# A change to a kernel

A Trainium2 kernel in raw Bass. Each change is traced through the code before it is run; then its result is given, and at the end why.

## The inputs

From the reference program:

~~~python
kernel_name = 'mk_pixart_seq_d2_seqx_r4_8d52cf'
~~~

The reference program's inputs, by name, type and shape:

~~~text
x: float32 [2, 1024, 256]
ctx_1024: float32 [2, 154, 256]
cond_1024: float32 [2, 256]
L0_xcond_Wq: float32 [256, 256]
L0_xcond_bq: float32 [256]
L0_xcond_Wkv: float32 [256, 512]
L0_xcond_bkv: float32 [512]
L0_xcond_Wp: float32 [256, 256]
L0_xcond_bp: float32 [256]
L0_xcond_Wss_q: float32 [256, 512]
L0_xcond_bss_q: float32 [512]
L0_xcond_Wss_kv: float32 [256, 512]
L0_xcond_bss_kv: float32 [512]
L1_xcond_ln_gamma: float32 [256]
L1_xcond_ln_beta: float32 [256]
L1_xcond_Wq: float32 [256, 256]
L1_xcond_Wk: float32 [256, 256]
L1_xcond_Wv: float32 [256, 256]
L1_xcond_router_W: float32 [768, 3]
L1_xcond_router_b: float32 [3]
L1_xcond_e_w1: float32 [3, 768, 512]
L1_xcond_e_b1: float32 [3, 512]
L1_xcond_e_w2: float32 [3, 512, 256]
L1_xcond_e_b2: float32 [3, 256]
L1_xcond_gate_w1: float32 [768, 256]
L1_xcond_gate_b1: float32 [256]
L1_xcond_gate_w2: float32 [256, 256]
L1_xcond_gate_b2: float32 [256]
L1_xcond_out_w: float32 [256, 256]
L1_xcond_out_b: float32 [256]
~~~

## The kernel

This version passes the check below. Parts that the changes do not touch are left out, as marked.

~~~python
from contextlib import ExitStack
import numpy as np
import concourse.bass as bass
from concourse import mybir
F32 = mybir.dt.float32
F32R = mybir.dt.float32r
I32 = mybir.dt.int32
ALU = mybir.AluOpType
ACT = mybir.ActivationFunctionType
AXX = mybir.AxisListType.X
P = 128
B, LQ, D = 2, 1024, 256
LK = 154
NH, DH = 16, 16
KC = D // P
CT = 512
NC = B * LQ // CT
CPB = NC // B
TJ = CT // P
GH = 4
NG = NH // GH
NU = NG + 1
GR = NC * NG
KP = 160
KT = LK - P
E, RH = 3, 512
HB = E * RH // P
GB = D // P
# ... lines 29 to 31 left out
EPS = 1e-5
TAIL3 = 96
SM = {}
# ... lines 35 to 40 left out
SMW = _at
SHAPES = {
# ... lines 43 to 50 left out
def build(nc, dram, out):
    ctx = ExitStack()
    with ctx:
        def sem(name):
            return ctx.enter_context(nc.semaphore(name))
        def sb(name, shape, dt=F32, where=ctx):
            return where.enter_context(nc.sbuf_tensor(name, list(shape), dt))
        pair = ctx.enter_context(nc.psum_tensor("pair", [P, 2, 512], F32))
        bank = [ctx.enter_context(nc.psum_tensor(f"bank{i}", [P, 512], F32)) for i in range(6)]
        B_S, B_P, B_ST, B_U, B_TOK = [pair[:, i, :] for i in range(2)], bank[0:2], bank[2:4], bank[4], bank[5]
        B_Y, B_G, B_SC, B_H, B_F = B_S, bank[0], bank[1], bank[2:4], bank[4:6]
        K_BANK = [B_ST[0], B_ST[1], B_P[0], B_P[1]]
        V_BANK = [B_U, B_TOK, B_S[0], B_S[1]]
        M_BANK = [B_TOK] * 4 + [(B_H[0], B_H[1], B_G)[n % 3] for n in range(8)]
        x = sb("x_sb", (P, NC * TJ, D))
        small = sb("small_sb", (P, SMW))
        ident = sb("ident_sb", (P, P))
        negI = sb("negI", (P, P), F32R)
        w1h = sb("w1h", (P, KC, W1N), F32R)
        w1l = sb("w1l", (P, KC, W1N), F32R)
        pre0 = ExitStack()
        ctxt = sb("ctx_sb", (P, 3, D), F32, pre0)
        vtf = sb("vtf", (P, D), F32, pre0)
        bv = sb("bv_sb", (P, D), F32, pre0)
# ... lines 75 to 87 left out
        rs = sb("rs", (P, 3, TJ + 3))
        def sm(name, i=0, n=1):
            return small[:, SM[name][0] + i:SM[name][0] + i + n]
        ops = ExitStack()
# ... lines 92 to 106 left out
        KAW, KBW = GH * LK + P, GH * P + P
        keys_ = sb("keys", (P, B, NG, KAW + KBW), F32R, l0)
# ... lines 109 to 111 left out
        wqh = sb("wqh", (P, KC, NG, P), F32R, l0)
        wql = sb("wql", (P, KC, NG, P), F32R, l0)
        ssc = sb("ssc", (P, 8, B), F32, l0)
# ... lines 115 to 123 left out
        wss = sb("wss_sb", (P, KC, 8, P), F32, pre)
        wk = sb("wk_sb", (P, KC, NG, P), F32, pre)
        wv = sb("wv_sb", (P, KC, D), F32, pre)
        wq = sb("wq_sb", (P, KC, NG, P), F32, pre)
# ... lines 128 to 137 left out
        csilu = sb("csilu", (P, KC, B), F32, l0)
# ... lines 139 to 159 left out
        lg = sb("lg", (P, TJ, E), F32, l1)
        lw = sb("lw", (P, TJ, E), F32, l1)
        lx = sb("lx", (P, TJ), F32, l1)
        le = sb("le", (P, TJ, E), F32, l1)
        pr = sb("pr", (P, 2, TJ, E), F32, l1)
        nx1 = sb("nx1", (P, 2, KC, CT), F32R, l1)
        nx = (nx0, nx1)
        hid = sb("hid", (P, 2, 4, CT), F32, l1)
        l1.close()
        ld = {n: sem(f"ld_{n}") for n in SHAPES if n not in ("x", "w1n", "w1a", "ew2T")}
        ld_x = [sem(f"ld_x{c}") for c in range(NC)]
        NW1 = W1N // 256
        PE_PIECES = [("w1a", i) for i in range(4)] + [("ew2T", i) for i in range(3)]
        ld_a, ld_b = [sem(f"ld_piece{i}") for i in range(7)], [sem(f"ld_w1n{i}") for i in range(NW1)]
        stored = sem("stored")
        silu_d, ss_mm, ss_r = sem("silu_done"), sem("ss_mm"), sem("ss_ready")
        zeroed, neg_r, wq_r = sem("zeroed"), sem("neg_ready"), sem("wq_split")
        cl_r, cl_t, xkv_r, x4_r, ones_r = sem("ctx_ln"), sem("ctx_t"), sem("xkv_ready"), sem("xkv4_ready"), sem("ones_ready")
        k_mm, kh_r, kg_r, v_mm, v_r, ka_r, kb_r = sem("k_mm"), sem("kh_ready"), sem("kg_ready"), sem("v_mm"), sem("v_ready"), sem("ka_ready"), sem("kb_ready")
        prep_mm, prep_r, w1_r = sem("prep_mm"), sem("prep_ready"), sem("w1_split")
        ln_r, ln_t, xf_r, xh_r, xl_r = sem("ln_ready"), sem("ln_taken"), sem("xf_ready"), sem("xh_ready"), sem("xl_ready")
# ... lines 181 to 193 left out
        OPS = [("pk", 0), ("pk", 1), ("kq", 0), ("kq", 1), ("v", 0), ("v", 1), ("mr", 0), ("mr", 1), ("b2", 0), ("b2", 1), ("cr",)]
        PREP = OPS + [("anchor", i) for i in range(4)] + [("w2", i, hf) for i in range(3) for hf in range(2)]
        PI = {t: n for n, t in enumerate(PREP)}
        def tile_steps(n):
            return ("uz", n), ("zt", n), ("wp", n)
        def l0_steps():
            yield ("proj", 0)
            for q in range(TJ):
                yield ("rows", 0, q)
            yield ("proj", 1)
            yield ("shift", 0)
            prep = 0
            for g in range(GR):
                c, gi = divmod(g, NG)
                n, m = g + 1, g + 2
                fill = [()] * 6
                first = list(front1(0))
                if c > 0 and gi < 2:
                    fill = [(s,) for t in (0, 1) for s in tile_steps(TJ * (c - 1) + 2 * gi + t)]
# ... lines 213 to 261 left out
        MP = [(b, i) for b in (0, None, 1) for i in range(4)]
        NM0 = 4
        def m_hi(n):
            return n + 1 + min(max(n - 3, 0), 4)
# ... lines 266 to 285 left out
        def between_steps():
            first = iter(list(front1(0))[7:])
            tail = [s for j in range(TJ) for s in tile_steps(TJ * (NC - 1) + j)]
            for n in range(len(tail)):
                yield tail[n]
                if n < len(MP) - NM0:
                    yield ("m", NM0 + n)
                yield from next(first, ())
        def l1_steps():
            for c in range(NC):
                take = front1(c + 1) if c + 1 < NC else iter(())
                experts = iter([("expert", c, e, j) for e in (0, 1) for j in range(TJ)])
                for i, m in enumerate(HORD):
                    yield ("hidden", c, m)
                    if 2 <= i < 6:
                        yield ("gate", TJ * c + i - 2)
                    if i < 4:
                        if c:
                            yield ("expert", c - 1, 2, i)
                    elif i >= 6:
                        yield next(experts)
                    yield from next(take, ())
            for j in range(TJ):
                yield ("expert", NC - 1, 2, j)
        LAST = TJ * (NC - 1)
        def tok_bank(n, step):
            return B_TOK if n < LAST else (B_TOK, B_U)[(3 * (n - LAST) + step) % 2]
        def feat(c):
            return [B_F[0][:, :], B_F[1][:, :]] if c else B_S
        HORD = [HB, HB + 1] + list(range(HB))
        def hid_buf(c, m):
            return hg[:, m - HB, :] if m >= HB else hid[:, (E * c + m // 4) % 2, m % 4, :]
        def walk(steps, parts):
            for s in steps:
                if s[0] in parts:
                    parts[s[0]](*s[1:])
        block = ctx.enter_context(nc.Block())
        @block.sync
        def _(sp):
            def load(dst, name):
                sp.dma_start(dst, dram[name]).then_inc(ld[name], 16)
            load(wss[:], "wss")
            load(small[:], "small")
            load(wk[:], "wk")
            load(wv[:], "wv")
            load(bv[:], "bv")
            load(wp[:], "wp")
            for c in range(1, NC):
                sp.dma_start(x[:, TJ * c:TJ * c + TJ, :], dram["x"][:, TJ * c:TJ * c + TJ, :]).then_inc(ld_x[c], 16)
            for n, (name, i) in enumerate(PE_PIECES):
                if n == 1:
                    sp.wait_ge(prep_r, len(OPS))
                    load(w1e[:], "w1e")
                if n:
                    pname, pi = PE_PIECES[n - 1]
                    sp.wait_ge(prep_mm, 1 + PI[("anchor", pi) if pname == "w1a" else ("w2", pi, 1)])
                w = min(512, SHAPES[name][2] - 512 * i)
                sp.dma_start(stage[0][:, :, 0:w], dram[name][:, :, 512 * i:512 * i + w]).then_inc(ld_a[n], 16)
            sp.wait_ge(x1_r, TJ * NC)
            load(gw2[:], "gw2")
            load(gb2[:], "gb2")
            for c in range(NC):
                sp.wait_ge(o_r, TJ * c + TJ)
                sp.dma_start(out[:, TJ * c:TJ * c + TJ, :], x[:, TJ * c:TJ * c + TJ, :]).then_inc(stored, 16)
            sp.wait_ge(stored, 16 * NC)
        @block.gpsimd
        def _(pool):
            count = [0]
            def link(ins):
                count[0] += 1
                ins.then_inc(pch, 1)
                pool.wait_ge(pch, count[0])
            g_ = nc.gpsimd
            g_.memset(keys_[:].bitcast(F32), 0.0).then_inc(zeroed, 1)
            g_.memset(nm[:].bitcast(F32), 0.0).then_inc(zeroed, 1)
            link(g_.memset(vmain[:], 0.0))
            g_.memset(vmain[:, :, :, DH:DH + 1], 1.0).then_inc(zeroed, 1)
            g_.memset(vtail[:], 0.0).then_inc(zeroed, 1)
            pool.wait_ge(zeroed, 4)
            pool.wait_ge(ld["small"], 16)
            pool.wait_ge(kh_r, NG)
            for j in range(GH):
                r = slice(32 * j, 32 * j + 32)
                for dst, o, w in ((P * j, 0, P), (P * GH + 32 * j, P, KT)):
                    g_.tensor_scalar(kb[r, :, :, dst:dst + w].rearrange("p b g n -> p g b n"), kh[r, :, :, o:o + w],
                                     small[r, SM["m0"][0]:SM["m0"][1]], small[r, SM["m16"][0]:SM["m16"][1]],
                                     ALU.mult, ALU.add).then_inc(kb_r, 1)
                    pool.wait_ge(kb_r, 2 * j + (1 if w == P else 2))
            for j in range(GH):
                r = slice(32 * j, 32 * j + 32)
                link(g_.tensor_copy(vtail[r, :, :, 32 * j + DH:32 * j + DH + 1].rearrange("p b g o -> p (b g) o"),
                                    small[r, SM["m26"][0]:SM["m26"][1]].unsqueeze(1).broadcast_to([32, B * NG, 1])))
            g_.tensor_copy(kq[:, :, :, LK:SC1], sm("rwn", 0, KC * E).rearrange("p (k e) -> p k e", k=KC)
                           .unsqueeze(2).broadcast_to([P, KC, B, E])).then_inc(ones_r, 1)
            pool.wait_ge(ones_r, 1)
            def xb(c, half):
                if (c, half) == (0, 0):
                    pool.wait_ge(ld["bp"], 16)
                for j in (2 * half, 2 * half + 1):
                    n = TJ * c + j
                    pool.wait_ge(ln_r, n + 1)
                    g_.tensor_tensor(x[:, n, :], x[:, n, :], bp[:], ALU.add).then_inc(xb_r, 1)
            def newton(n):
                y, v, t = rs[:, 0, 0:TJ], rs[:, 1, 0:TJ], rs[:, 2, 0:TJ]
                pool.wait_ge(rg_r, n)
                for i in range(3):
                    link(g_.tensor_tensor(t, y, y, ALU.mult))
                    link(g_.tensor_tensor(t, t, v, ALU.mult))
                    link(g_.tensor_scalar(t, t, 1.5, None, ALU.subtract))
                    ins = g_.tensor_tensor(y, t, y, ALU.mult)
                    if i < 2:
                        link(ins)
                ins.then_inc(rs_r, 1)
            def piece(i):
                o = slice(256 * i, 256 * i + 256)
                pool.wait_ge(ld_b[i], 16)
                g_.tensor_copy(w1h[:, :, o], stage[1][:]).then_inc(w1_r, 1)
                pool.wait_ge(w1_r, 2 * i + 1)
                g_.tensor_tensor(w1l[:, :, o], stage[1][:], w1h[:, :, o], ALU.subtract).then_inc(w1_r, 1)
                if i + 1 < NW1:
                    pool.wait_ge(w1_r, 2 * i + 2)
                    pool.dma_start(stage[1][:], dram["w1n"][:, :, 256 * (i + 1):256 * (i + 2)]).then_inc(ld_b[i + 1], 16)
            def av(g):
                if g < NW1:
                    piece(g)
            pool.dma_start(stage[1][:], dram["w1n"][:, :, 0:256]).then_inc(ld_b[0], 16)
            xb(0, 0)
            xb(0, 1)
            walk(l0_steps(), {"xt": xb, "av": av, "rsqrt": newton, "ln_stats": lambda c: newton(NC + c)})
            pool.wait_ge(m_h, m_hi(7))
            for b in range(B):
                pool.dma_start(mt[64:96, b, :], mt[32 * b:32 * b + 32, b, :]).then_inc(mt_r, 16)
            def expert(c, e, j):
                if e < E - 1:
                    return
                n = TJ * c + j
                pool.wait_ge(y_r, TJ * (E * c + e) + j + 1)
                pool.wait_ge(th_r, n + 1)
                link(g_.tensor_scalar(th[:, j, :], th[:, j, :], 1.0, None, ALU.add))
                link(g_.tensor_tensor(acc[:, j, :], th[:, j, :], acc[:, j, :], ALU.mult))
                g_.tensor_tensor(x[:, n, :], x[:, n, :], acc[:, j, :], ALU.add).then_inc(o_r, 1)
            walk(l1_steps(), {"expert": expert, "ln_stats": lambda c: newton(NC + c)})
        @block.scalar
        def _(act):
            def load(dst, name):
                act.dma_start(dst, dram[name]).then_inc(ld[name], 16)
            load(ctxt[:], "ctx")
            act.dma_start(x[:, 0:TJ, :], dram["x"][:, 0:TJ, :]).then_inc(ld_x[0], 16)
            load(ident[:], "ident")
            load(wq[:], "wq")
# ... lines 436 to 442 left out
            A = nc.scalar.activation
            act.wait_ge(ld["small"], 16)
            A(csilu[:], small[:, 0:KC * B].rearrange("p (k b) -> p k b", k=KC), ACT.Silu).then_inc(silu_d, 1)
            act.wait_ge(ss_r, 1)
            act.wait_ge(cl_t, 1)
            for k in range(KC):
                for b in range(B):
                    for dst, o, w in ((0, P * b, P), (P, B * P + 32 * b, 32)):
                        A(xkv[:, k, b, dst:dst + w], B_S[k][:, o:o + w], ACT.Identity, bias=ssc[:, 6 + k, b:b + 1],
                          scale=ssc[:, 4 + k, b:b + 1]).then_inc(xkv_r, 1)
            def xt(c, half):
                b = c // CPB
                act.wait_ge(ln_t, 2 * c + half + 1)
                if c:
                    act.wait_ge(xl_r, 2 * (c - 1) + half + 1)
                o = 2 * P * half
                for k in range(KC):
                    A(xf[:, k, o:o + 2 * P], B_TOK[:, 2 * P * k:2 * P * k + 2 * P], ACT.Identity, bias=ssc[:, 2 + k, b:b + 1],
                      scale=ssc[:, k, b:b + 1]).then_inc(xf_r, 1)
            xt(0, 0)
            xt(0, 1)
            for gi in range(NG):
                act.wait_ge(k_mm, gi + 1)
                A(kh[:, gi], K_BANK[gi][:, 0:B * KP].rearrange("p (b n) -> p b n", b=B), ACT.Identity,
                  bias=sm("bk", gi)).then_inc(kh_r, 1)
            act.wait_ge(ld["wq"], 16)
            A(wqh[:], wq[:], ACT.Copy).then_inc(wq_r, 1)
            def proj(g):
                act.wait_ge(pj_d, g + 1)
                if g >= 2:
                    act.wait_ge(st_d, (GH + 1) * (g - 1))
                A(qh[:, g % 2, :], B_P[g % 2][:, :], ACT.Identity, bias=sm("bq", g % NG)).then_inc(qh_r, 1)
            def keys(g, k):
                n = (GH + 1) * g + k
                act.wait_ge(st_d, n + 1)
                if k == 0 and g:
                    act.wait_ge(av_d, g)
                if n == 0:
                    act.wait_ge(v_r, 2 * B)
                A(pt[:, k, :], B_ST[n % 2][:, :], ACT.Exp, scale=DH ** -0.5).then_inc(ex_d, 1)
            def av(g):
                c = g // NG
                act.wait_ge(av_d, g + 1)
                if g >= NU:
                    act.wait_ge(uz_d, TJ * ((g - NU) // NG + 1))
                A(u[:, g % NU, :], B_U[:, :], ACT.Copy).then_inc(u_r, 1)
            def ztr(n):
                act.wait_ge(zt_d, n + 1)
                if n >= 2:
                    act.wait_ge(wp_d, n - 1)
                A(zt[:, n % 2, :, :], tok_bank(n, 1)[:, 0:D].rearrange("p (k n) -> p k n", k=KC), ACT.Copy).then_inc(zt_r, 1)
            def mpiece(n):
                b, i = MP[n]
                w = min(512, W1N - 512 * i)
                act.wait_ge(m_mm, n + 1)
                src = M_BANK[n]
                o = slice(512 * i, 512 * i + w)
                if b is None:
                    A(mt[0:32, 0, o], src[0:32, 0:w], ACT.Copy).then_inc(m_h, 1)
                    A(mt[32:64, 1, o], src[32:64, 0:w], ACT.Copy).then_inc(m_h, 1)
                else:
                    A(mh[:, b, o], src[:, 0:w], ACT.Copy).then_inc(m_h, 1)
            def nxf_(c):
                act.wait_ge(l_t, TJ * (c + 1))
                if c:
                    act.wait_ge(sc_d, TJ * c)
                for k in range(KC):
                    if c:
                        act.wait_ge(nl_r, KC * (c - 1) + k + 1)
                    A(nxf[:, k, :], feat(c)[k], ACT.Identity, bias=sm("beta", k), scale=sm("gamma", k)).then_inc(nf_r, 1)
            def score(n):
                act.wait_ge(nm1_r, n + 1)
                if n >= 2:
                    act.wait_ge(lg_r, n - 1)
                A(pe_[:, n % 2, :], B_SC[:, 0:LK], ACT.Exp, bias=nmx[:, n % 2:n % 2 + 1],
                  accum_out=sme[:, n % 2:n % 2 + 1]).then_inc(e1_d, 1)
            def router(c):
                act.wait_ge(w_t, TJ * (c + 1))
                if c == 0:
                    act.wait_ge(av_d, GR)
                if c >= 2:
                    act.wait_ge(h_mm, M1 * (c - 1))
                A(wh[:, c % 2, :], feat(c)[0][:, :], ACT.Copy).then_inc(wh_r, 1)
                A(wt[:, c % 2, :], feat(c)[1][0:TAIL3, :], ACT.Copy).then_inc(wh_r, 1)
                act.wait_ge(le_r, 2 * c + 1)
                A(le[:], lg[:], ACT.Exp).then_inc(le_r, 1)
            def hidden(c, m):
                n = M1 * c + HORD.index(m)
                act.wait_ge(h_mm, n + 1)
                q = E * c + m // 4
                if m >= HB:
                    if c:
                        act.wait_ge(g_mm, TJ * c)
                elif q >= 2:
                    act.wait_ge(y_mm, TJ * (q - 1))
                A(hid_buf(c, m), B_H[n % 2][:, :], ACT.Silu, bias=ab1[:, m, c // CPB:c // CPB + 1]).then_inc(h_r, 1)
            def gate(n):
                act.wait_ge(gz_r, n + 1)
                if n >= TJ:
                    act.wait_ge(o_r, n - TJ + 1)
                A(th[:, n % TJ, :], gz[:, n % 2, :], ACT.Tanh, scale=0.5).then_inc(th_r, 1)
            first = {"m": mpiece, "nxf": nxf_, "score": score, "router": router}
            walk(l0_steps(), {"xt": xt, "proj": proj, "keys": keys, "av": av, "zt": ztr, **first})
# ... lines 546 to 548 left out
        def _(dve):
            V = nc.vector
            count = [0]
            def link(ins):
                count[0] += 1
                ins.then_inc(dch, 1)
                dve.wait_ge(dch, count[0])
            def stats(tiles):
                for t, src in tiles:
                    w = src.shape[0]
                    ins = V.bn_stats(st6[0:w, t, :], src)
                link(ins)
                for t, src in tiles:
                    w = src.shape[0]
                    ins = V.bn_aggr(mv[0:w, t, :], st6[0:w, t, :])
                link(ins)
            def guess(n=TJ):
                y, v, t = rs[:, 0, 0:n], rs[:, 1, 0:n], rs[:, 2, 0:n]
                link(V.tensor_scalar(v, mv[:, 0:n, 1], EPS, None, ALU.add))
                link(V.tensor_scalar(t.bitcast(I32), v.bitcast(I32), 1, None, ALU.logical_shift_right))
                V.tensor_scalar(y.bitcast(I32), t.bitcast(I32), -1.0, float(0x5F3759DF - 2 ** 31), ALU.mult, ALU.add)
                return V.tensor_scalar(v, v, 0.5, None, ALU.mult)
            def rsqrt(n=TJ):
                y, v, t = rs[:, 0, 0:n], rs[:, 1, 0:n], rs[:, 2, 0:n]
                link(guess(n))
                for _ in range(3):
                    link(V.tensor_tensor(t, y, y, ALU.mult))
                    link(V.tensor_tensor(t, t, v, ALU.mult))
                    link(V.scalar_tensor_tensor(y, t, 1.5, y, ALU.subtract, ALU.mult))
            def normalised(dst, t, src, rows=P):
                return V.tensor_scalar(dst, src, mv[0:rows, t, 0:1], rs[0:rows, 0, t:t + 1], ALU.subtract, ALU.mult)
            def norm(c, half):
                if c and half == 0:
                    dve.wait_ge(rs_r, c)
                for j in (2 * half, 2 * half + 1):
                    n = TJ * c + j
                    if n >= 2:
                        dve.wait_ge(ln_t, 2 * c + half)
                    normalised(lnt[:, j % 2, :], j, x[:, n, :]).then_inc(ln_r, 1)
            def xsplit(c, half):
                o = slice(2 * P * half, 2 * P * half + 2 * P)
                dve.wait_ge(xf_r, KC * (2 * c + half + 1))
                if c:
                    dve.wait_ge(pj_d, NG * c)
                V.tensor_copy(xh[:, :, o], xf[:, :, o]).then_inc(xh_r, 1)
                dve.wait_ge(xh_r, 2 * c + half + 1)
                V.tensor_tensor(xl[:, :, o], xf[:, :, o], xh[:, :, o], ALU.subtract).then_inc(xl_r, 1)
            link(V.memset(mv[:], 1.0))
            dve.wait_ge(ld["ctx"], 16)
            stats([(TJ + t, ctxt[0:P if t < 2 else 64, t, :]) for t in range(3)])
            dve.wait_ge(ld_x[0], 16)
            stats([(j, x[:, j, :]) for j in range(TJ)])
            rsqrt(TJ + 3)
            for t in range(3):
                w = P if t < 2 else 64
                normalised(ctxt[0:w, t, :], TJ + t, ctxt[0:w, t, :], w).then_inc(cl_r, 1)
            dve.wait_ge(ld["small"], 16)
            dve.wait_ge(ss_mm, 1)
            for i in range(0, 8, 2):
                ins = V.scalar_tensor_tensor(ssc[:, i:i + 2, :], B_U[:, B * i:B * (i + 2)].rearrange("p (m b) -> p m b", b=B),
                                             1.0 if i % 4 == 0 else 0.0, sm("bss", i, 2).unsqueeze(2).broadcast_to([P, 2, B]),
                                             ALU.add, ALU.add)
            ins.then_inc(ss_r, 1)
            norm(0, 0)
            norm(0, 1)
            dve.wait_ge(ld["ident"], 16)
            V.tensor_scalar(negI[:], ident[:], -1.0, None, ALU.mult).then_inc(neg_r, 1)
            dve.wait_ge(xkv_r, 2 * KC * B)
            for k in range(KC):
                ins = V.tensor_copy(xkv4[:, k, :, :, :], xkv[:, k, :, P:KP].unsqueeze(2).broadcast_to([P, B, GH, 32]))
            ins.then_inc(x4_r, 1)
            xsplit(0, 0)
            for gi in range(NG):
                dve.wait_ge(kh_r, gi + 1)
                link(V.tensor_scalar(kg[:, gi], kh[:, gi, :, 0:LK], sm("m1"), None, ALU.mult))
                V.scalar_tensor_tensor(kg[:, gi], K_BANK[gi][:, 0:B * KP].rearrange("p (b n) -> p b n", b=B)[:, :, 0:LK],
                                       sm("bk", gi), kg[:, gi], ALU.add, ALU.subtract).then_inc(kg_r, 1)
            dve.wait_ge(kg_r, NG)
            xsplit(0, 1)
            dve.wait_ge(wq_r, 1)
            V.tensor_tensor(wql[:], wq[:], wqh[:], ALU.subtract).then_inc(wq_r, 1)
            dve.wait_ge(zeroed, 1)
            for j in range(GH):
                r = slice(32 * j, 32 * j + 32)
                for dst, o, w in ((LK * j, 0, LK), (LK * GH + 32 * j, P, KT)):
                    ins = V.tensor_copy(ka[r, :, :, dst:dst + w].rearrange("p b g n -> p g b n"), kg[r, :, :, o:o + w])
            ins.then_inc(ka_r, 1)
            dve.wait_ge(ld["bv"], 16)
            dve.wait_ge(zeroed, 4)
            for n in range(2 * B):
                b, tail = n % B, n // B
                src = V_BANK[n]
                dve.wait_ge(v_mm, n + 1)
                if not tail:
                    V.tensor_tensor(vmain[:, b, :, 0:DH], src[:, 0:D].rearrange("p (h d) -> p h d", h=NH),
                                    bv[:].rearrange("p (h d) -> p h d", h=NH), ALU.add).then_inc(v_r, 1)
                else:
                    link(V.tensor_tensor(vtf[:], src[:, 0:D], bv[:], ALU.add))
                    for j in range(GH):
                        r = slice(32 * j, 32 * j + 32)
                        ins = V.tensor_scalar(vtail[r, b, :, 32 * j:32 * j + DH],
                                              vtf[r, :].rearrange("p (g j d) -> p g j d", g=NG, j=GH)[:, :, j, :],
                                              small[r, SM["m26"][0]:SM["m26"][1]], None, ALU.mult)
                    ins.then_inc(v_r, 1)
                    dve.wait_ge(v_r, n + 1)
            def chunk_stats(c, half):
                if half == 0:
                    dve.wait_ge(ld_x[c], 16)
                stats([(j, x[:, TJ * c + j, :]) for j in (2 * half, 2 * half + 1)])
            def chunk_rsqrt(c):
                guess().then_inc(rg_r, 1)
            def rows(g, q):
                n = TJ * g + q
                dve.wait_ge(s1_d, n + 1)
                if g >= 2:
                    dve.wait_ge(nm_d, g - 1)
                V.tensor_reduce(nm[:, g % 2, q, :].rearrange("p (h w) -> p h w", w=32)[:, :, DH:DH + 1],
                                pair[:, :, 0:2 * LK].rearrange("p s (a n) -> p s a n", a=2), AXX, ALU.max).then_inc(mx_d, 1)
            def shift(g):
                dve.wait_ge(nm_d, g + 1)
                dve.wait_ge(qh_r, g + 1)
                if g >= 2:
                    dve.wait_ge(st_d, (GH + 1) * (g - 1))
                V.scalar_tensor_tensor(ql[:, g % 2, :], B_P[g % 2][:, :], sm("bq", g % NG), qh[:, g % 2, :],
                                       ALU.add, ALU.subtract).then_inc(ql_r, 1)
            def uz(n):
                dve.wait_ge(uz_d, n + 1)
                heads = tok_bank(n, 0)[:, :].rearrange("p (h w) -> p h w", w=32)
                link(V.reciprocal(rz[:], heads[:, :, DH]))
                if n >= 2:
                    dve.wait_ge(zt_d, n - 1)
                V.tensor_tensor(z[:, n % 2, :].rearrange("p (h d) -> p h d", h=NH), heads[:, :, 0:DH],
                                rz[:].unsqueeze(2).broadcast_to([P, NH, DH]), ALU.mult).then_inc(z_r, 1)
            def wproj(n):
                dve.wait_ge(wp_d, n + 1)
                dve.wait_ge(xb_r, n + 1)
                V.tensor_tensor(x[:, n, :], tok_bank(n, 2)[:, 0:D], x[:, n, :], ALU.add).then_inc(x1_r, 1)
            def prep(n):
                t = PREP[n]
                dve.wait_ge(prep_mm, n + 1)
# ... lines 689 to 717 left out
            def mpiece(n):
                b, i = MP[n]
                w = min(512, W1N - 512 * i)
                o = slice(512 * i, 512 * i + w)
                dve.wait_ge(m_h, m_hi(n))
                src = M_BANK[n]
                if b is None:
                    V.tensor_tensor(mt[32:64, 0, o], src[0:32, 0:w], mt[0:32, 0, o], ALU.subtract)
                    ins = V.tensor_tensor(mt[0:32, 1, o], src[32:64, 0:w], mt[32:64, 1, o], ALU.subtract)
                else:
                    ins = V.tensor_tensor(ml[:, b, o], src[:, 0:w], mh[:, b, o], ALU.subtract)
                ins.then_inc(m_l, 1)
            def ln_stats(c):
                dve.wait_ge(x1_r, TJ * (c + 1))
                stats([(j, x[:, TJ * c + j, :]) for j in range(TJ)])
                guess().then_inc(rg_r, 1)
            def ln(c, half):
                if c == 0 and half == 0:
                    dve.wait_ge(pj_d, GR)
                    dve.wait_ge(nm_d, GR)
                    link(V.memset(pn3[:], 0.0))
                if half == 0:
                    dve.wait_ge(rs_r, NC + c)
                for j in (2 * half, 2 * half + 1):
                    n = TJ * c + j
                    if n >= 2:
                        dve.wait_ge(l_t, n - 1)
                    normalised(lnt1[:, n % 2, :], j, x[:, n, :]).then_inc(l_r, 1)
            def nxsplit(c):
                for k in range(KC):
                    dve.wait_ge(nf_r, KC * c + k + 1)
                    if c >= 2:
                        dve.wait_ge(h_mm, M1 * (c - 1))
                    V.tensor_copy(nx[c % 2][:, 0, k, :], nxf[:, k, :]).then_inc(nh_r, 1)
                    dve.wait_ge(nh_r, KC * c + k + 1)
                    V.tensor_tensor(nx[c % 2][:, 1, k, :], nxf[:, k, :], nx[c % 2][:, 0, k, :], ALU.subtract).then_inc(nl_r, 1)
            def score(n):
                j = n % TJ
                dve.wait_ge(sc_d, n + 1)
                if j == 0 and n:
                    dve.wait_ge(le_r, 2 * (n // TJ))
                link(V.tensor_copy(lg[:, j, :], B_SC[:, LK:SC1]))
                V.tensor_reduce(nmx[:, n % 2:n % 2 + 1], B_SC[:, 0:LK], AXX, ALU.max, negate=True).then_inc(nm1_r, 1)
# ... lines 761 to 775 left out
            def router(c):
                b = c // CPB
                dve.wait_ge(wh_r, 2 * c + 1)
                V.tensor_tensor(wl[:, c % 2, :], feat(c)[0][:, :], wh[:, c % 2, :], ALU.subtract).then_inc(w_r, 1)
                dve.wait_ge(wh_r, 2 * c + 2)
                V.tensor_tensor(wt[64:96, c % 2, :], feat(c)[1][64:96, :], wt[64:96, c % 2, :], ALU.subtract).then_inc(w_r, 1)
                dve.wait_ge(lg_r, TJ * (c + 1))
                link(V.tensor_tensor(lg[:], lg[:], lw[:], ALU.add))
                link(V.tensor_tensor(lg[:], lg[:], cr[:, b, :].unsqueeze(1).broadcast_to([P, TJ, E]), ALU.add))
                link(V.tensor_reduce(lx[:], lg[:], AXX, ALU.max))
                V.tensor_tensor(lg[:], lg[:], lx[:].unsqueeze(2).broadcast_to([P, TJ, E]), ALU.subtract).then_inc(le_r, 1)
                dve.wait_ge(le_r, 2 * c + 2)
                link(V.tensor_reduce(lx[:], le[:], AXX, ALU.add))
# ... lines 789 to 791 left out
            def gate(n):
                if n == 0:
                    dve.wait_ge(ld["gb2"], 16)
                dve.wait_ge(g_mm, n + 1)
                if n >= 2:
                    dve.wait_ge(th_r, n - 1)
                V.tensor_tensor(gz[:, n % 2, :], B_G[:, 0:D], gb2[:], ALU.add).then_inc(gz_r, 1)
            def expert(c, e, j):
                n = TJ * (E * c + e) + j
                a, p_ = acc[:, j, :], pr[:, c % 2, j, e:e + 1]
                if e == 0:
                    if c:
                        dve.wait_ge(o_r, TJ * (c - 1) + j + 1)
                    link(V.tensor_scalar(a, b2[:, e, :], p_, None, ALU.mult))
                else:
                    link(V.scalar_tensor_tensor(a, b2[:, e, :], p_, a, ALU.mult, ALU.add))
                dve.wait_ge(y_mm, n + 1)
                V.scalar_tensor_tensor(a, B_Y[n % 2][:, 0:D], p_, a, ALU.mult, ALU.add).then_inc(y_r, 1)
            front_parts = {"ln_stats": ln_stats, "ln": ln, "nxf": nxsplit, "score": score, "weights": weights,
                           "router": router}
            out_parts = {"uz": uz, "wp": wproj, "m": mpiece}
            walk(l0_steps(), {"stats": chunk_stats, "rsqrt": chunk_rsqrt, "norm": norm, "split": xsplit, "rows": rows, "shift": shift, "prep": prep,
                              **out_parts, **front_parts})
            walk(between_steps(), {**out_parts, **front_parts})
            walk(l1_steps(), {"gate": gate, "expert": expert, **front_parts})
        @block.tensor
        def _(pe):
            mm = nc.tensor.matmul
            def same(column):
                return column.broadcast_to([P, P])
            def passes(dst, terms, first=True, last=True, free=False):
                for i, (a, b_) in enumerate(terms):
                    ins = mm(dst, a, b_, start=first and i == 0, stop=last and i == len(terms) - 1,
                             skip_group_check=free)
                return ins
            pe.wait_ge(ld["wss"], 16)
            pe.wait_ge(silu_d, 1)
            for m in range(8):
                ins = passes(B_U[:, B * m:B * m + B], [(wss[:, k, m, :], csilu[:, k, :]) for k in range(KC)])
            ins.then_inc(ss_mm, 1)
            pe.wait_ge(ld["ident"], 16)
            for t in range(3):
                pe.wait_ge(cl_r, t + 1)
                w = P if t < 2 else 64
                for k in range(KC):
                    ins = nc.tensor.transpose(B_S[k][:, P * t:P * t + w], ctxt[0:w, t, P * k:P * k + P], ident[0:w, 0:w])
            ins.then_inc(cl_t, 1)
            tok = [None, None]
            def take_tok(freed, value):
                if tok[0] is not None:
                    pe.wait_ge(tok[0], tok[1])
                tok[0], tok[1] = freed, value
            def xt(c, half):
                take_tok(xf_r, KC * (2 * c + half + 1))
                for j in (2 * half, 2 * half + 1):
                    pe.wait_ge(ln_r, TJ * c + j + 1)
                    for k in range(KC):
                        ins = nc.tensor.transpose(B_TOK[:, 2 * P * k + P * (j % 2):2 * P * k + P * (j % 2) + P],
                                                  lnt[:, j % 2, P * k:P * k + P], ident[:])
                ins.then_inc(ln_t, 1)
            xt(0, 0)
            pe.wait_ge(ld["wk"], 16)
            pe.wait_ge(xkv_r, 2 * KC * B)
            for g in range(NG):
                passes(K_BANK[g][:, 0:B * KP],
                       [(wk[:, k, g, :], xkv[:, k, :, :].rearrange("p b n -> p (b n)")) for k in range(KC)]).then_inc(k_mm, 1)
                if g == 0:
                    xt(0, 1)
            pe.wait_ge(ld["wv"], 16)
            pe.wait_ge(x4_r, 1)
            pe.wait_ge(ss_r, 1)
            pe.wait_ge(xf_r, 2 * KC)
            for n in range(2 * B):
                b, tail = n % B, n // B
                passes(V_BANK[n][:, 0:D],
                       [((xkv4[:, k, b, :, :].rearrange("p a n -> p (a n)") if tail else xkv[:, k, b, 0:P]), wv[:, k, :])
                        for k in range(KC)]).then_inc(v_mm, 1)
            tok[0], tok[1] = v_r, 2
            def proj(g):
                c, gi = divmod(g, NG)
                if g == 0:
                    pe.wait_ge(wq_r, 2)
                if g < 2:
                    pe.wait_ge(kg_r, g + 3)
                else:
                    pe.wait_ge(ql_r, g - 1)
                pe.wait_ge(xl_r, 2 * (c + 1))
                h, l = xh, xl
                terms = []
                for k in range(KC):
                    terms += [(wqh[:, k, gi, :], h[:, k, :]), (wqh[:, k, gi, :], l[:, k, :]), (wql[:, k, gi, :], h[:, k, :])]
                passes(B_P[g % 2][:, :], terms, last=False, free=True).then_inc(pj_d, 1)
            def rows(g, q):
                c, gi = divmod(g, NG)
                n = TJ * g + q
                pe.wait_ge(qh_r, g + 1)
                if n == 0:
                    pe.wait_ge(ka_r, 1)
                    pe.wait_ge(v_r, 2 * B)
                else:
                    pe.wait_ge(mx_d, n)
                for s in range(2):
                    ins = mm(B_S[s][:, 0:2 * LK], qh[:, g % 2, P * q:P * q + P],
                             ka[:, c // CPB, gi, 2 * LK * s:2 * LK * (s + 1)], start=True, stop=True)
                ins.then_inc(s1_d, 1)
            def shift(g):
                pe.wait_ge(neg_r, 1)
                for q in range(TJ):
                    pe.wait_ge(mx_d, TJ * g + q + 1)
                    ins = mm(B_P[g % 2][:, P * q:P * q + P], nm[:, g % 2, q, :], negI[:], start=False, stop=q == TJ - 1,
                             skip_group_check=True)
                ins.then_inc(nm_d, 1)
            def keys(g, k):
                c, gi = divmod(g, NG)
                b = c // CPB
                n = (GH + 1) * g + k
                if k == 0:
                    pe.wait_ge(ql_r, g + 1)
                if n == 0:
                    pe.wait_ge(kb_r, 2 * GH)
                    pe.wait_ge(kg_r, 2)
                if n >= 2:
                    pe.wait_ge(ex_d, n - 1)
                if k < GH:
                    a, b_ = ka[:, b, gi, LK * k:LK * k + P], kb[:, b, gi, P * k:P * k + P]
                else:
                    a, b_ = ka[:, b, gi, LK * GH:LK * GH + P], kb[:, b, gi, P * GH:P * GH + P]
                passes(B_ST[n % 2][:, :], [(a, qh[:, g % 2, :]), (b_, ql[:, g % 2, :])]).then_inc(st_d, 1)
            def av(g):
                c, gi = divmod(g, NG)
                b = c // CPB
                if g == 0:
                    pe.wait_ge(v_r, 2 * B)
                    pe.wait_ge(ones_r, 1)
                else:
# ... lines 927 to 934 left out
            def uz(n):
                c, j = divmod(n, TJ)
                pe.wait_ge(u_r, NG * (c + 1))
                if n <= LAST:
                    take_tok(z_r, n + 1)
                dst = tok_bank(n, 0)
                for gi in range(NG):
                    ins = nc.tensor.transpose(dst[:, P * gi:P * gi + P], u[:, (NG * c + gi) % NU, P * j:P * j + P], ident[:])
                ins.then_inc(uz_d, 1)
            def ztr(n):
                if n < LAST:
                    take_tok(zt_r, n + 1)
                else:
                    pe.wait_ge(z_r, n + 1)
                    pe.wait_ge(x1_r, n)
                dst = tok_bank(n, 1)
                for k in range(KC):
                    ins = nc.tensor.transpose(dst[:, P * k:P * k + P], z[:, n % 2, P * k:P * k + P], ident[:])
                ins.then_inc(zt_d, 1)
            def wproj(n):
                if n == 0:
                    pe.wait_ge(ld["wp"], 16)
                if n < LAST:
                    take_tok(x1_r, n + 1)
                else:
                    pe.wait_ge(zt_r, n + 1)
                passes(tok_bank(n, 2)[:, 0:D], [(zt[:, n % 2, k, :], wp[:, k, :]) for k in range(KC)]).then_inc(wp_d, 1)
            def prep(n):
                t = PREP[n]
                if n:
# ... lines 965 to 1033 left out
            def score(n):
                c, j = divmod(n, TJ)
                pe.wait_ge(nf_r, KC * (c + 1))
                if n == 0:
                    pe.wait_ge(prep_r, PI[("cr",)] + 1)
                    pe.wait_ge(ql_r, GR)
                if n:
                    pe.wait_ge(e1_d, n)
                passes(B_SC[:, 0:SC1], [(nxf[:, k, P * j:P * j + P], kq[:, k, c // CPB, :]) for k in range(KC)]).then_inc(sc_d, 1)
            def wtr(n):
                c, j = divmod(n, TJ)
                pe.wait_ge(pn_r, n + 1)
                nc.tensor.transpose(feat(c)[0][:, P * j:P * j + P], pn[:, n % 2, :], ident[:])
                nc.tensor.transpose(feat(c)[1][0:TAIL3, P * j:P * j + P], pn3[:, n % 2].rearrange("p a n -> p (a n)"),
                                    ident[:]).then_inc(w_t, 1)
            def hidden(c, m):
# ... lines 1050 to 1053 left out
                if m == HB:
                    pe.wait_ge(nl_r, KC * (c + 1))
                    pe.wait_ge(w_r, 2 * (c + 1))
                    pe.wait_ge(m_l, 8 if b == 0 else len(MP))
                    pe.wait_ge(mt_r, 16 * B)
                if n >= 2:
# ... lines 1060 to 1065 left out
                terms += [(mh[:, b, o], wh[:, c % 2, :]), (mh[:, b, o], wl[:, c % 2, :]), (ml[:, b, o], wh[:, c % 2, :]),
                          (mt[:, b, o], wt[:, c % 2, :])]
                passes(B_H[n % 2][:, :], terms).then_inc(h_mm, 1)
            def gate(n):
                c, j = divmod(n, TJ)
                if n == 0:
                    pe.wait_ge(ld["gw2"], 16)
                pe.wait_ge(h_r, M1 * c + GB)
                if n:
                    pe.wait_ge(gz_r, n)
                passes(B_G[:, 0:D], [(hg[:, k, P * j:P * j + P], gw2[:, k, :]) for k in range(KC)]).then_inc(g_mm, 1)
            def expert(c, e, j):
                q = E * c + e
                n = TJ * q + j
                pe.wait_ge(h_r, M1 * c + GB + 4 * (e + 1))
                if n >= 2:
                    pe.wait_ge(y_r, n - 1)
                passes(B_Y[n % 2][:, 0:D], [(hid[:, q % 2, r, P * j:P * j + P], w2[:, 4 * e + r, :]) for r in range(4)]).then_inc(y_mm, 1)
            rows_parts = {"uz": uz, "zt": ztr, "wp": wproj, "m": mpiece}
            front_parts = {"nxt": nxt, "score": score, "wtr": wtr}
            walk(l0_steps(), {"xt": xt, "proj": proj, "rows": rows, "shift": shift, "keys": keys, "av": av, "prep": prep,
                              **rows_parts, **front_parts})
            walk(between_steps(), {**rows_parts, **front_parts})
            walk(l1_steps(), {"nxt": nxt, "score": score, "wtr": wtr, "hidden": hidden, "gate": gate, "expert": expert})
def laid_out(v):
    f = lambda name: np.ascontiguousarray(v[name])
    chunks = lambda w: w.reshape(w.shape[0] // P, P, -1).transpose(1, 0, 2)
    rep = lambda row, n=P: np.broadcast_to(row, (n,) + row.shape)
    x, ctx_, cond = f("x"), f("ctx_1024"), f("cond_1024")
    zeros = lambda *s: np.zeros(s, x.dtype)
# ... lines 1096 to 1102 left out
    bss = np.concatenate([f("L0_xcond_bss_q"), f("L0_xcond_bss_kv")])
# ... lines 1104 to 1131 left out
def kernel(**inputs):
    import concourse.bacc as bacc
    from concourse.bass_utils import run_bass_kernel_spmd
    nc = bacc.Bacc("TRN2", target_bir_lowering=False, num_devices=1)
    arrays = laid_out({k: np.asarray(v) for k, v in inputs.items()})
    dram = {n: nc.dram_tensor(f"in_{n}", s, F32, kind="ExternalInput").ap() for n, s in SHAPES.items()}
    out = nc.dram_tensor("out_x", SHAPES["x"], F32, kind="ExternalOutput").ap()
    build(nc, dram, out)
    r = run_bass_kernel_spmd(nc, [{f"in_{n}": a for n, a in arrays.items()}], core_ids=[0])
    return r.results[0]["out_x"].transpose(1, 0, 2).reshape(B, LQ, D)
~~~

## The check

Each version is built for the chip and then run in the instruction-level simulator with its race detector on. The run must end, and the outputs must be finite and agree with the reference within bounds. A version can fail by a data race, a semaphore race, a deadlock, NaN or inf, wrong values, a read of memory that it has not written, or a refusal by the build. The simulator fills memory that was never written with NaN and refuses most reads of bytes that still belong to an earlier tile. The race detector takes semaphore waits and drains, with what follows from them, as order. Queue order serves between TensorE's matmuls and transposes, except in the row-tile case below; on another engine it does not order a compute instruction's write after an earlier compute instruction's read, whatever the distance. It also counts as data races, when nothing orders them, two engines on one PSUM bank and 32-partition quadrant, reads included; two matmuls from different row tiles of one tiling mode into one bank and quadrant; and two Pool instructions in which different Q7 cores both read or both write the same 16 partitions, the cores being counted from each operand's start partition. A wait on an engine's compute instruction covers its earlier compute instructions. Most reads of SBUF or PSUM bytes last written under another tensor's name are refused, padding included.

## Change 1, to the kernel above

~~~diff
--- before.py
+++ after.py
@@ -59,8 +59,9 @@
         bank = [ctx.enter_context(nc.psum_tensor(f"bank{i}", [P, 512], F32)) for i in range(6)]
         B_S, B_P, B_ST, B_U, B_TOK = [pair[:, i, :] for i in range(2)], bank[0:2], bank[2:4], bank[4], bank[5]
         B_Y, B_G, B_SC, B_H, B_F = B_S, bank[0], bank[1], bank[2:4], bank[4:6]
+        SS_BANK = [B_U, B_P[1]]
         K_BANK = [B_ST[0], B_ST[1], B_P[0], B_P[1]]
-        V_BANK = [B_U, B_TOK, B_S[0], B_S[1]]
+        V_BANK = [B_U, B_TOK, B_ST[0], B_ST[1]]
         M_BANK = [B_TOK] * 4 + [(B_H[0], B_H[1], B_G)[n % 3] for n in range(8)]
         x = sb("x_sb", (P, NC * TJ, D))
         small = sb("small_sb", (P, SMW))
@@ -200,6 +201,7 @@
             yield ("proj", 0)
             for q in range(TJ):
                 yield ("rows", 0, q)
+                yield ("val", q)
             yield ("proj", 1)
             yield ("shift", 0)
             prep = 0
@@ -324,9 +326,11 @@
         def _(sp):
             def load(dst, name):
                 sp.dma_start(dst, dram[name]).then_inc(ld[name], 16)
-            load(wss[:], "wss")
             load(small[:], "small")
-            load(wk[:], "wk")
+            for half in (1, 0):
+                sp.dma_start(wss[:, :, 4 * half:4 * half + 4, :], dram["wss"][:, :, 4 * half:4 * half + 4, :]).then_inc(ld["wss"], 16)
+                if half:
+                    load(wk[:], "wk")
             load(wv[:], "wv")
             load(bv[:], "bv")
             load(wp[:], "wp")
@@ -363,6 +367,11 @@
             g_.memset(vtail[:], 0.0).then_inc(zeroed, 1)
             pool.wait_ge(zeroed, 4)
             pool.wait_ge(ld["small"], 16)
+            pool.wait_ge(ld["wq"], 16)
+            g_.tensor_copy(wqh[:], wq[:]).then_inc(wq_r, 1)
+            pool.wait_ge(wq_r, 1)
+            g_.tensor_tensor(wql[:], wq[:], wqh[:], ALU.subtract).then_inc(wq_r, 1)
+            pool.wait_ge(wq_r, 2)
             pool.wait_ge(kh_r, NG)
             for j in range(GH):
                 r = slice(32 * j, 32 * j + 32)
@@ -459,14 +468,13 @@
                 for k in range(KC):
                     A(xf[:, k, o:o + 2 * P], B_TOK[:, 2 * P * k:2 * P * k + 2 * P], ACT.Identity, bias=ssc[:, 2 + k, b:b + 1],
                       scale=ssc[:, k, b:b + 1]).then_inc(xf_r, 1)
+            act.wait_ge(ss_r, 2)
             xt(0, 0)
             xt(0, 1)
             for gi in range(NG):
                 act.wait_ge(k_mm, gi + 1)
                 A(kh[:, gi], K_BANK[gi][:, 0:B * KP].rearrange("p (b n) -> p b n", b=B), ACT.Identity,
                   bias=sm("bk", gi)).then_inc(kh_r, 1)
-            act.wait_ge(ld["wq"], 16)
-            A(wqh[:], wq[:], ACT.Copy).then_inc(wq_r, 1)
             def proj(g):
                 act.wait_ge(pj_d, g + 1)
                 if g >= 2:
@@ -602,17 +610,18 @@
             for t in range(3):
                 w = P if t < 2 else 64
                 normalised(ctxt[0:w, t, :], TJ + t, ctxt[0:w, t, :], w).then_inc(cl_r, 1)
-            dve.wait_ge(ld["small"], 16)
-            dve.wait_ge(ss_mm, 1)
-            for i in range(0, 8, 2):
-                ins = V.scalar_tensor_tensor(ssc[:, i:i + 2, :], B_U[:, B * i:B * (i + 2)].rearrange("p (m b) -> p m b", b=B),
-                                             1.0 if i % 4 == 0 else 0.0, sm("bss", i, 2).unsqueeze(2).broadcast_to([P, 2, B]),
-                                             ALU.add, ALU.add)
-            ins.then_inc(ss_r, 1)
             norm(0, 0)
-            norm(0, 1)
             dve.wait_ge(ld["ident"], 16)
             V.tensor_scalar(negI[:], ident[:], -1.0, None, ALU.mult).then_inc(neg_r, 1)
+            dve.wait_ge(ld["small"], 16)
+            for half in (1, 0):
+                dve.wait_ge(ss_mm, 2 - half)
+                for i in (4 * half, 4 * half + 2):
+                    ins = V.scalar_tensor_tensor(ssc[:, i:i + 2, :], SS_BANK[half][:, B * i:B * (i + 2)].rearrange("p (m b) -> p m b", b=B),
+                                                 1.0 if i % 4 == 0 else 0.0, sm("bss", i, 2).unsqueeze(2).broadcast_to([P, 2, B]),
+                                                 ALU.add, ALU.add)
+                ins.then_inc(ss_r, 1)
+            norm(0, 1)
             dve.wait_ge(xkv_r, 2 * KC * B)
             for k in range(KC):
                 ins = V.tensor_copy(xkv4[:, k, :, :, :], xkv[:, k, :, P:KP].unsqueeze(2).broadcast_to([P, B, GH, 32]))
@@ -623,21 +632,21 @@
                 link(V.tensor_scalar(kg[:, gi], kh[:, gi, :, 0:LK], sm("m1"), None, ALU.mult))
                 V.scalar_tensor_tensor(kg[:, gi], K_BANK[gi][:, 0:B * KP].rearrange("p (b n) -> p b n", b=B)[:, :, 0:LK],
                                        sm("bk", gi), kg[:, gi], ALU.add, ALU.subtract).then_inc(kg_r, 1)
+                if gi == 0:
+                    xsplit(0, 1)
             dve.wait_ge(kg_r, NG)
-            xsplit(0, 1)
-            dve.wait_ge(wq_r, 1)
-            V.tensor_tensor(wql[:], wq[:], wqh[:], ALU.subtract).then_inc(wq_r, 1)
             dve.wait_ge(zeroed, 1)
             for j in range(GH):
                 r = slice(32 * j, 32 * j + 32)
                 for dst, o, w in ((LK * j, 0, LK), (LK * GH + 32 * j, P, KT)):
                     ins = V.tensor_copy(ka[r, :, :, dst:dst + w].rearrange("p b g n -> p g b n"), kg[r, :, :, o:o + w])
             ins.then_inc(ka_r, 1)
-            dve.wait_ge(ld["bv"], 16)
-            dve.wait_ge(zeroed, 4)
-            for n in range(2 * B):
+            def val(n):
                 b, tail = n % B, n // B
                 src = V_BANK[n]
+                if n == 0:
+                    dve.wait_ge(ld["bv"], 16)
+                    dve.wait_ge(zeroed, 4)
                 dve.wait_ge(v_mm, n + 1)
                 if not tail:
                     V.tensor_tensor(vmain[:, b, :, 0:DH], src[:, 0:D].rearrange("p (h d) -> p h d", h=NH),
@@ -810,7 +819,7 @@
             front_parts = {"ln_stats": ln_stats, "ln": ln, "nxf": nxsplit, "score": score, "weights": weights,
                            "router": router}
             out_parts = {"uz": uz, "wp": wproj, "m": mpiece}
-            walk(l0_steps(), {"stats": chunk_stats, "rsqrt": chunk_rsqrt, "norm": norm, "split": xsplit, "rows": rows, "shift": shift, "prep": prep,
+            walk(l0_steps(), {"val": val, "stats": chunk_stats, "rsqrt": chunk_rsqrt, "norm": norm, "split": xsplit, "rows": rows, "shift": shift, "prep": prep,
                               **out_parts, **front_parts})
             walk(between_steps(), {**out_parts, **front_parts})
             walk(l1_steps(), {"gate": gate, "expert": expert, **front_parts})
@@ -824,11 +833,13 @@
                     ins = mm(dst, a, b_, start=first and i == 0, stop=last and i == len(terms) - 1,
                              skip_group_check=free)
                 return ins
+            def ss(half):
+                for m in range(4 * half, 4 * half + 4):
+                    ins = passes(SS_BANK[half][:, B * m:B * m + B], [(wss[:, k, m, :], csilu[:, k, :]) for k in range(KC)])
+                ins.then_inc(ss_mm, 1)
             pe.wait_ge(ld["wss"], 16)
             pe.wait_ge(silu_d, 1)
-            for m in range(8):
-                ins = passes(B_U[:, B * m:B * m + B], [(wss[:, k, m, :], csilu[:, k, :]) for k in range(KC)])
-            ins.then_inc(ss_mm, 1)
+            ss(1)
             pe.wait_ge(ld["ident"], 16)
             for t in range(3):
                 pe.wait_ge(cl_r, t + 1)
@@ -849,6 +860,8 @@
                         ins = nc.tensor.transpose(B_TOK[:, 2 * P * k + P * (j % 2):2 * P * k + P * (j % 2) + P],
                                                   lnt[:, j % 2, P * k:P * k + P], ident[:])
                 ins.then_inc(ln_t, 1)
+            pe.wait_ge(ld["wss"], 32)
+            ss(0)
             xt(0, 0)
             pe.wait_ge(ld["wk"], 16)
             pe.wait_ge(xkv_r, 2 * KC * B)
@@ -857,16 +870,19 @@
                        [(wk[:, k, g, :], xkv[:, k, :, :].rearrange("p b n -> p (b n)")) for k in range(KC)]).then_inc(k_mm, 1)
                 if g == 0:
                     xt(0, 1)
-            pe.wait_ge(ld["wv"], 16)
-            pe.wait_ge(x4_r, 1)
-            pe.wait_ge(ss_r, 1)
-            pe.wait_ge(xf_r, 2 * KC)
-            for n in range(2 * B):
+            def val(n):
                 b, tail = n % B, n // B
+                if n == 0:
+                    pe.wait_ge(ld["wv"], 16)
+                    pe.wait_ge(x4_r, 1)
+                    pe.wait_ge(ss_r, 2)
+                elif n == 1:
+                    take_tok(v_r, 2)
+                else:
+                    pe.wait_ge(kg_r, n - 1)
                 passes(V_BANK[n][:, 0:D],
                        [((xkv4[:, k, b, :, :].rearrange("p a n -> p (a n)") if tail else xkv[:, k, b, 0:P]), wv[:, k, :])
                         for k in range(KC)]).then_inc(v_mm, 1)
-            tok[0], tok[1] = v_r, 2
             def proj(g):
                 c, gi = divmod(g, NG)
                 if g == 0:
@@ -887,7 +903,6 @@
                 pe.wait_ge(qh_r, g + 1)
                 if n == 0:
                     pe.wait_ge(ka_r, 1)
-                    pe.wait_ge(v_r, 2 * B)
                 else:
                     pe.wait_ge(mx_d, n)
                 for s in range(2):
@@ -909,7 +924,7 @@
                     pe.wait_ge(ql_r, g + 1)
                 if n == 0:
                     pe.wait_ge(kb_r, 2 * GH)
-                    pe.wait_ge(kg_r, 2)
+                    pe.wait_ge(v_r, 2 * B)
                 if n >= 2:
                     pe.wait_ge(ex_d, n - 1)
                 if k < GH:
@@ -1083,7 +1098,7 @@
                 passes(B_Y[n % 2][:, 0:D], [(hid[:, q % 2, r, P * j:P * j + P], w2[:, 4 * e + r, :]) for r in range(4)]).then_inc(y_mm, 1)
             rows_parts = {"uz": uz, "zt": ztr, "wp": wproj, "m": mpiece}
             front_parts = {"nxt": nxt, "score": score, "wtr": wtr}
-            walk(l0_steps(), {"xt": xt, "proj": proj, "rows": rows, "shift": shift, "keys": keys, "av": av, "prep": prep,
+            walk(l0_steps(), {"xt": xt, "val": val, "proj": proj, "rows": rows, "shift": shift, "keys": keys, "av": av, "prep": prep,
                               **rows_parts, **front_parts})
             walk(between_steps(), {**rows_parts, **front_parts})
             walk(l1_steps(), {"nxt": nxt, "score": score, "wtr": wtr, "hidden": hidden, "gate": gate, "expert": expert})
~~~

### Trace

1. The diff, hunk by hunk.
 - Banks: `SS_BANK = [B_U, B_P[1]]` is new; `V_BANK[2:4]` moves from `B_S` to `B_ST`.
 - `l0_steps`: `("val", q)` follows each `("rows", 0, q)`.
 - sync: `small` is loaded first; `wss` becomes two DMAs (half 1, then half 0) with `wk` between them, both incrementing `ld["wss"]`.
 - gpsimd: `wqh` and `wql` are made here, using `wq_r` 1 and 2.
 - scalar: a wait on `ss_r` 2 precedes `xt(0, 0)`; the `wqh` copy is removed.
 - vector: `norm(0, 0)`, `negI`, `ssc` in two halves, `norm(0, 1)`; `xsplit(0, 1)` moves after `kg` 0; the `wql` subtract is removed; the value work becomes `val(n)`.
 - vector walk: `val` is added.
 - tensor: `ss(half)`, with waits on `ld["wss"]` 16 and 32; `val(n)` with new waits; `rows` loses `v_r`; `keys` swaps `kg_r` 2 for `v_r` 4; the walk gains `val`.

2. The `wss` load. The loop `for half in (1, 0)` issues `wss[:, :, 4:8, :]` with `.then_inc(ld["wss"], 16)`, then `load(wk[:], "wk")`, then `wss[:, :, 0:4, :]` with `.then_inc(ld["wss"], 16)`. No `sp.wait_ge` stands between them, so both `wss` DMAs can be in flight together on one semaphore, made once by `ld = {n: sem(f"ld_{n}") ...}`. TensorE does `pe.wait_ge(ld["wss"], 16)`, then `pe.wait_ge(silu_d, 1)`, then `ss(1)`, which reads `wss[:, k, 4:8, :]`.
 Question: does the value 16 mean that half 1 has landed? The destinations start with 128 partitions, so each DMA's 16 can come as 16 separate +1 writes. The Trainium skill's DMA page says that completion is not FIFO per issuing engine, and that with two DMAs in flight on one semaphore an intermediate threshold can be filled by the later one's early engines. For example, 12 from half 1 and 4 from half 0 meet the wait while 4 engines' share of half 1 is missing.
 Does something else order it? `silu_d` depends on `ld["small"]` and ACT work only. `small` precedes on the SP queue, which says nothing about `wss`. The wait at 32 comes only after `ss(1)` and the `ctxt` transposes. The `wk` DMA between the halves increments `ld["wk"]`, and nothing waits on it there. So the wait at 16 can be met by different increments. This is a finding.

3. Are other semaphores shared in this manner? `stored` and `mt_r` are waited on only at their full totals, `16 * NC` and `16 * B`, so no intermediate threshold exists for them. `ld_x`, `ld_a` and `ld_b` are one semaphore per transfer. The intermediate wait on `ld["wss"]` is the only such one among the printed loads.

4. `ss` banks. `ss(1)` writes `bank[1]` columns 8 to 15, since `B * m` runs from 8 to 14 in pairs. DVE reads `SS_BANK[1][:, 8:12]` and `[:, 12:16]` after `ss_mm` 1. `ss(0)` writes `B_U` 0 to 7 and DVE reads after `ss_mm` 2. The next writer of `bank[1]` is `K_BANK[3]`: TensorE has waited for `xkv_r` 8 or more, and ACT made those after `ss_r` 1. The next writer of `B_U` is `val(0)`, behind `pe.wait_ge(ss_r, 2)`. Both close.

5. Does the startup deadlock? DVE: `cl_r`, `norm(0, 0)` (tiles 0 and 1, no `ln_t` wait), `negI`, `ss_mm` 1, `ss_mm` 2, `norm(0, 1)` waiting `ln_t` 1. TensorE: `ss(1)`, context transposes after `cl_r` 3, `ss(0)`, `xt(0, 0)` needing `ln_r` 2 at its last tile. The order `ss(0)` before `xt(0, 0)` agrees with DVE. ACT waits `ss_r` 1 and `cl_t`, writes `xkv`, waits `ss_r` 2, runs `xt(0, 0)`. No cycle. `ssc` 4 to 7 is written before `xkv`, and 0 to 3 before `xt`.

6. `xsplit(0, 1)` after `kg` 0 waits `xf_r` 4. TensorE issues `xt(0, 1)` after K matmul 0, with `take_tok` waiting `xf_r` 2 from ACT, and then waits `ln_r` 4 from `norm(0, 1)`, earlier on DVE. ACT does both `xt` calls before `kh`. It closes.

7. `wqh` and `wql` on Pool. The operands are SBUF, `wq` is covered by `ld["wq"]` 16, and the subtract waits `wq_r` 1. `proj(0)` waits `wq_r` 2, now Pool increments only; the ACT and DVE increments were removed with their waits. It closes.

8. `val` in the first rows. TensorE runs `proj(0)`, rows 0, val 0, rows 1, val 1, and so on; DVE follows the same generator.
 - n = 0: `B_U`, `ss_r` 2.
 - n = 1: `take_tok(v_r, 2)` first waits the stored `(xf_r, 4)`, so ACT has finished `B_TOK`; the next token user waits `v_r` 2.
 - n = 2: `B_ST[0]` with `kg_r` 1; `kg` 0 itself waited `kh_r` 1, so both readers of `K_BANK[0]` are done.
 - n = 3: `B_ST[1]` with `kg_r` 2.
 - `keys` at n = 0 waits `v_r` 4, which covers both `B_ST` banks, and `av(0)` waits `v_r` 4 for `B_U`.
 `rows(0, 0)` needs no `v_r`, because `B_S` no longer holds values; `xkv_r` was waited on earlier.

9. `vtf` in `val(2)` and `val(3)`: the subtile operations wait behind `link`, and `dve.wait_ge(v_r, n + 1)` comes before the rewrite. `vmain` and `vtail` are behind `zeroed` 4, waited at n = 0.

10. Lifetime of `wv` (stack `pre`) and of `bv` and `vtf` (stack `pre0`): their reads now come after `proj(0)`, and `qh` is written after `pj_d` 1. Which tensors take over these bytes is in omitted lines 75 to 87 and 128 to 137. The printed code does not settle it, and no claim rests on it.

11. Weighing. Step 2 is met first, at the first matmul, and needs no hidden line: two unordered DMA increments feed one semaphore with a wait at 16. The consequence could also appear as a data race on `wss`, but the wait that different increments can meet is the direct description. The banks and the order of `val` close in steps 4 to 8; the aliasing in step 10 remains open but later. The forecast is a semaphore race on `ld["wss"]`.

Verdict before the run: it fails with a semaphore race (chance of passing: 7 in 100).

### Result

The version failed with a semaphore race.

~~~text
SemaphoreRace: PE (I-2596) waits for semaphore $104 ld_wss >= 16, which can be met by SP (I-53) (incremented it to 16) and also by SP (I-55) (incremented it to 32): on hardware the wait may pass after either.
~~~

## Trying a fix

Step 2 found this fault. SP I-53 and I-55 are its two `wss` DMAs, raising $104 `ld_wss` to 16 and 32; PE I-2596 is its wait for 16 before `ss(1)`. Each half needs its own semaphore, so the split load survives; waiting for 32 would not.

~~~diff
--- before.py
+++ after.py
@@ -170,4 +170,5 @@
         ld = {n: sem(f"ld_{n}") for n in SHAPES if n not in ("x", "w1n", "w1a", "ew2T")}
         ld_x = [sem(f"ld_x{c}") for c in range(NC)]
+        ld_wss0 = sem("ld_wss_half0")
         NW1 = W1N // 256
         PE_PIECES = [("w1a", i) for i in range(4)] + [("ew2T", i) for i in range(3)]
@@ -329,5 +330,5 @@
             load(small[:], "small")
             for half in (1, 0):
-                sp.dma_start(wss[:, :, 4 * half:4 * half + 4, :], dram["wss"][:, :, 4 * half:4 * half + 4, :]).then_inc(ld["wss"], 16)
+                sp.dma_start(wss[:, :, 4 * half:4 * half + 4, :], dram["wss"][:, :, 4 * half:4 * half + 4, :]).then_inc(ld["wss"] if half else ld_wss0, 16)
                 if half:
                     load(wk[:], "wk")
@@ -861,5 +862,5 @@
                                                   lnt[:, j % 2, P * k:P * k + P], ident[:])
                 ins.then_inc(ln_t, 1)
-            pe.wait_ge(ld["wss"], 32)
+            pe.wait_ge(ld_wss0, 16)
             ss(0)
             xt(0, 0)
~~~

Half 1 alone raises `ld["wss"]` to 16 and half 0 alone raises `ld_wss0` to 16, so each wait counts one whole DMA before its matmuls. The patch costs one more semaphore and moves no work. The main risk is the open point of step 10: `val` now reads `wv` after `proj(0)`, and `qh` or another tensor may take over those bytes. That place is unprinted, so a pass is likely but not sure. Chance of passing: 68 in 100.

The patched version passed the check.

The pass confirms that each wait for 16 now counts one transfer. The patch cures the fault and keeps the split load, its issue order and both places of the `ss` calls, at the cost of one more semaphore. The forecast left the reuse of the `wv` bytes open, as those lines are unprinted; the check raised nothing there. The patched version was not run on a chip. No other printed load needs the same mending.

## Why change 1 failed

The deciding rule is in the Trainium skill's DMA page and in the message. A DMA's 16 is made up by engines that finish independently, so a sum of 16 may mix two transfers in flight; the page asks for one semaphore per in-flight slot. Before the change `wss` came in one DMA, so 16 was its full count. The result on a chip could be wrong too: the page reports stale reads from this arrangement on trn2, though this kernel was not run there.

The trace in hindsight. The trace's forecast was right, by the real cause. Step 2 decided it, and its example of 12 plus 4 increments adds to 16.

The deciding step 2 holds. Recounted: `ss(1)` writes columns 8 to 15, `xkv_r` reaches 2·KC·B = 8, and `xt(0, 1)` follows a wait of `xf_r` 2, with `xf_r` 4 after it.

Step 10 left the reuse of `wv`, `bv` and `vtf` bytes open because lines 75 to 87 and 128 to 137 are left out. The patched version keeps that placement and the moved `val` work, and passed, so the check has no objection to them; for the chip that settles nothing. The trace named no second fault, and the run showed none.

To carry over. When one load is split into several DMAs, check whether they still share a completion semaphore: a wait below the full total does not tell which part has landed, unless the later DMA is issued only after the earlier one's full count has arrived, or after the wait itself has passed.
